# A change to a kernel

A Trainium2 kernel in Tile for eight cores. Each change is traced through the code before it is run; then its result is given, and at the end why.

## The inputs

From the reference program:

~~~python
kernel_name = 'mk_adj_resnorm_d4_adj_r2_aa1e63'
~~~

The reference program's inputs, by name, type and shape, before any split over the cores:

~~~text
x: bfloat16 [2048, 256]
adj: bfloat16 [2048, 2048]
L0_gnn_W: bfloat16 [8, 256, 32]
L0_gnn_b: bfloat16 [8, 32]
L1_gnn_W: bfloat16 [256, 1024]
L1_gnn_a: bfloat16 [4, 512, 1]
L2_gnn_W1: bfloat16 [512, 256]
L2_gnn_b1: bfloat16 [256]
L2_gnn_W2: bfloat16 [512, 256]
L2_gnn_b2: bfloat16 [256]
L3_gnn_W: bfloat16 [256, 256]
~~~

## The kernel

This version passes the check below.

~~~python
import concourse.bass as bass
from concourse import mybir
from concourse.masks import make_identity
BF = mybir.dt.bfloat16
F32 = mybir.dt.float32
ACTF = mybir.ActivationFunctionType
ALU = mybir.AluOpType
ENG = mybir.EngineType
CL = 20.0
LEAD = 3
def input_shard_spec():
    return {"adj": (("core_a", "core_b", "hbm"), None)}
def kernel(tc, ins, outs):
    nc = tc.nc
    out = outs[0]
    groups = [list(range(8))]
    x, adj = ins["x"], ins["adj"]
    W0, b0 = ins["L0_gnn_W"], ins["L0_gnn_b"]
    W1, a1 = ins["L1_gnn_W"], ins["L1_gnn_a"]
    W2a, b2a, W2b, b2b = ins["L2_gnn_W1"], ins["L2_gnn_b1"], ins["L2_gnn_W2"], ins["L2_gnn_b2"]
    W3 = ins["L3_gnn_W"]
    with tc.sbuf_pool(name="sb", bufs=1) as sb, tc.sbuf_pool(name="wk", bufs=2) as wk, \
            tc.psum_pool(name="ps", bufs=1) as ps, \
            tc.manual_schedule(engines={ENG.PE, ENG.DVE, ENG.Activation, ENG.Pool}):
        def bank_a(shape, dt=F32):
            return ps.tile(shape, dt, name="pa", tag="a", bufs=4)
        def bank_t(shape, dt=BF):
            return ps.tile(shape, dt, name="pt", tag="t", bufs=2)
        def bank_y():
            return ps.tile([128, 256], F32, name="py", tag="y", bufs=2)
        a16 = sb.tile([16, 128], BF, name="a16")
        W1_sb = [sb.tile([128, 1024], BF, name=f"W1_sb{k}") for k in range(2)]
        adj_sb = [sb.tile([128, 2, 512], BF, name=f"adj_sb{g}") for g in range(4)]
        x_all = [sb.tile([128, 2, 2, 256], BF, name=f"x_all{g}") for g in range(4)]
        x_own = sb.tile([128, 2, 256], BF, name="x_own")
        W0_sb = [sb.tile([128, 8, 32], BF, name=f"W0_sb{k}") for k in range(2)]
        bias = sb.tile([128, 3, 256], BF, name="bias")
        nc.gpsimd.memset(bias[:], 0.0)
        W2a_sb = sb.tile([128, 4, 256], BF, name="W2a_sb")
        W2b_sb = sb.tile([128, 4, 256], BF, name="W2b_sb")
        W3_sb = sb.tile([128, 2, 256], BF, name="W3_sb")
        adjv = adj[:, :].rearrange("(p b) j -> p b j", b=2)
        xv = x[:, :].rearrange("(r p f) d -> p r f d", r=8, p=128)
        nc.sync.dma_start(out=a16[:], in_=a1[:, :, :].flatten().rearrange("(q d) -> q d", d=128))
        pid = nc.sync.partition_id()
        for g in range(4):
            nc.sync.dma_start(out=adj_sb[g][:], in_=adjv[:, :, g * 512:(g + 1) * 512])
        for g in range(4):
            if g == 2:
                for kc in range(2):
                    nc.sync.dma_start(out=W1_sb[kc][:], in_=W1[kc * 128:(kc + 1) * 128, :])
            if g == 3:
                for kc in range(2):
                    nc.sync.dma_start(out=W0_sb[kc][:], in_=W0[:, kc * 128:(kc + 1) * 128, :].rearrange("h k e -> k h e"))
            nc.sync.dma_start(out=x_all[g][:], in_=xv[:, 2 * g:2 * g + 2])
            if g == 0:
                for n, bsrc in enumerate((b0[:, :].flatten(), b2a[:], b2b[:])):
                    nc.sync.dma_start(out=bias[0:1, n], in_=bsrc.unsqueeze(0))
        nc.sync.dma_start(out=x_own[:], in_=x[bass.ds(pid * 256, 256), :].rearrange("(p f) d -> p f d", f=2))
        nc.scalar.preload_act_table_set("natural_log_exp_and_others")
        ident = sb.tile([128, 128], BF, name="ident")
        make_identity(nc, ident[:])
        junk = sb.tile([128, 512], BF, name="junk")
        nc.vector.memset(junk[:], 0.0)
        ones = sb.tile([128, 128], BF, name="ones")
        nc.vector.memset(ones[:], 1.0)
        eps = sb.tile([128, 1], F32, name="eps")
        nc.vector.memset(eps[:], 1e-5)
        nm256 = sb.tile([128, 128], BF, name="nm256")
        nc.vector.memset(nm256[:], -1.0 / 256)
        one1 = sb.tile([128, 1], F32, name="one1")
        nc.vector.memset(one1[:], 1.0)
        identp = sb.tile([128, 2, 256], BF, name="identp")
        nc.gpsimd.memset(identp[:], 0.0)
        for b in range(2):
            nc.gpsimd.tensor_copy(identp[:, b, b * 128:(b + 1) * 128], ident[:])
        X1 = [sb.tile([128, 136], F32, name=f"X1own{b}") for b in range(2)]
        X1b = [X1[b][:].bitcast(BF) for b in range(2)]
        x1 = [X1b[b][:, 0:256] for b in range(2)]
        E1f = [sb.tile([128, 8, 136], F32, name=f"E1_{b}") for b in range(2)]
        E1 = [E1f[b][:].bitcast(BF) for b in range(2)]
        XH = sb.tile([128, 3, 2, 132], F32, name="XH")
        XHb = XH[:].bitcast(BF)
        EH32 = [None] + [sb.tile([128, 8, 2, 132], F32, name=f"EH{h}") for h in range(1, 4)]
        EH = [None] + [EH32[h][:].bitcast(BF) for h in range(1, 4)]
        nc.gpsimd.memset(XHb[:, :, :, 256:258], 0.0)
        for b in range(2):
            nc.gpsimd.memset(X1[b][:], 0.0)
            nc.gpsimd.memset(X1b[b][:, 256:257], 4.0)
        e2_own = sb.tile([128, 2, 256], BF, name="e2_own")
        e3_own = sb.tile([128, 2, 256], BF, name="e3_own")
        e4_own = sb.tile([128, 2, 256], BF, name="e4_own")
        o_own = sb.tile([128, 2, 256], BF, name="o_own")
        E2 = [sb.tile([128, 8, 256], BF, name=f"E2_{b}") for b in range(2)]
        E3 = [sb.tile([128, 8, 256], BF, name=f"E3_{b}") for b in range(2)]
        E4 = [sb.tile([128, 8, 256], BF, name=f"E4_{b}") for b in range(2)]
        EO = [sb.tile([128, 8, 256], BF, name=f"EO_{b}") for b in range(2)]
        adjT = sb.tile([128, 16, 2, 128], BF, name="adjT")
        eaT = [[sb.tile([128, 4, 256], BF, name=f"eaT{f}_{q}") for q in range(2)] for f in range(2)]
        def warm(n, width=256, early=False):
            pt = bank_y() if early else bank_t([128, 512], F32)
            for _ in range(n):
                nc.tensor.matmul(pt[:, 0:width], lhsT=junk[:, 0:128], rhs=junk[:, 0:width], start=True, stop=True)
        def exchange(pairs):
            with tc.collective(replica_groups=groups, shared_outs=[o[:] for o, _ in pairs], sems=len(pairs)) as cc:
                for sem, (o, i) in zip(cc.sems, pairs):
                    inc = cc.remote_dma_broadcast_einops(o[:], i, remote_sem=sem, repeat="R p f -> S p R f")
                    cc.wait_inc(sem, inc, acquire=[o[:]])
        def agg_mm(accs, src, n, c, extra):
            for dc in range(2):
                nc.tensor.matmul(accs[dc][:], lhsT=src[:, dc * 128:(dc + 1) * 128],
                                 rhs=adjT[:, c].rearrange("p a i -> p (a i)"),
                                 start=(n == 0 and not extra), stop=(n == 15))
        def evac_agg(accs):
            res = wk.tile([128, 2, 256], BF, name="aggT")
            nc.scalar.copy(res[:, 0], accs[0][:])
            nc.vector.tensor_copy(res[:, 1], accs[1][:])
            return res
        def ln_stats(src):
            st = wk.tile([128, 6], F32, name="st", bufs=4)
            mv = wk.tile([128, 2], F32, name="mv", bufs=4)
            lv = wk.tile([128, 1], F32, name="lv", bufs=4)
            rs = wk.tile([128, 1], F32, name="rs", bufs=4)
            nc.vector.bn_stats(st[:], src)
            nc.vector.bn_aggr(mv[:], st[:])
            nc.scalar.activation(lv[:], mv[:, 1:2], ACTF.Ln, bias=eps[:])
            nc.scalar.activation(rs[:], lv[:], ACTF.Exp, scale=-0.5)
            return mv, rs
        def ln_apply(dst, src, mv, rs):
            nc.vector.tensor_scalar(dst, src, mv[:, 0:1], rs[:], ALU.subtract, ALU.mult)
        def transpose_own(dst, src, b):
            pt = bank_t([128, 2, 128])
            for dc in range(2):
                nc.tensor.transpose(pt[:, dc], src[:, b, dc * 128:(dc + 1) * 128], ident[:])
            nc.vector.tensor_copy(dst[:, :, b * 128:(b + 1) * 128], pt[:])
        def adj_tr(g):
            pt = bank_t([128, 4, 2, 128])
            for c in range(4):
                r, f = (4 * g + c) // 2, c % 2
                for b in range(2):
                    nc.tensor.transpose(pt[:, c, b], adj_sb[g][:, b, (r % 2) * 256 + f:(r % 2) * 256 + 256:2], ident[:])
            nc.vector.tensor_copy(adjT[:, 4 * g:4 * g + 4], pt[:])
            for f in range(2):
                nc.scalar.activation(eaT[f][g // 2][:, 2 * (g % 2):2 * (g % 2) + 2],
                                     adjT[:, 4 * g + f:4 * g + 4:2].rearrange("p r a i -> p r (a i)"), ACTF.Exp)
        accs = [bank_a([128, 256]) for _ in range(2)]
        def agg0(g):
            for c in range(4 * g, 4 * g + 4):
                agg_mm(accs, x_all[g][:, (c // 2) % 2, c % 2], c, c, False)
        warm(12, early=True)
        for g in range(4):
            adj_tr(g)
            if g < 2:
                warm(2, early=True)
        aT = sb.tile([128, 16], BF, name="aT")
        bT = sb.tile([128, 2], F32, name="bT")
        pt = bank_t([128, 16])
        nc.tensor.transpose(pt[:], a16[:], ident[0:16, 0:16])
        nc.vector.tensor_copy(aT[:], pt[:])
        agg0(0)
        pt = bank_t([128, 2, 128])
        for dc in range(2):
            nc.tensor.transpose(pt[:, dc], bias[:, 0, dc * 128:(dc + 1) * 128], ident[:])
        nc.vector.tensor_copy(bT[:], pt[:, :, 0])
        agg0(1)
        W1T = sb.tile([128, 2, 8, 128], BF, name="W1T")
        for kc in range(2):
            pt = bank_t([128, 8, 128])
            for q in range(8):
                nc.tensor.transpose(pt[:, q], W1_sb[kc][:, q * 128:(q + 1) * 128], ident[:])
            (nc.vector.tensor_copy if kc else nc.scalar.copy)(W1T[:, kc], pt[:])
        pw = bank_a([128, 2, 4, 2])
        pm = bank_t([128, 8], F32)
        Wa = sb.tile([128, 2, 8], BF, name="Wa")
        Wac = sb.tile([128, 2, 8], BF, name="Wac")
        def wa_mm():
            for kc in range(2):
                for h in range(4):
                    for dc in range(2):
                        nc.tensor.matmul(pw[:, kc, h], lhsT=W1T[:, kc, 2 * h + dc],
                                         rhs=aT[:, 4 * h + dc:4 * h + 4:2], start=(dc == 0), stop=(dc == 1))
            nc.vector.tensor_copy(Wa[:].rearrange("p c (s h) -> p c s h", s=2), pw[:].rearrange("p c h s -> p c s h"))
        W0f = [W0_sb[kc][:].rearrange("p h e -> p (h e)") for kc in range(2)]
        W0T = sb.tile([128, 2, 2, 128], BF, name="W0T")
        Wz = sb.tile([128, 2, 8], BF, name="Wz")
        xbT = sb.tile([128, 2, 256], BF, name="xbT")
        agg0(2)
        wa_mm()
        pt = bank_t([128, 2, 2, 128])
        for kc in range(2):
            for dc in range(2):
                nc.tensor.transpose(pt[:, dc, kc], W0f[kc][:, dc * 128:(dc + 1) * 128], ident[:])
        nc.scalar.copy(W0T[:], pt[:])
        for kc in range(2):
            nc.tensor.matmul(pm[:], lhsT=nm256[:], rhs=Wa[:, kc], start=(kc == 0), stop=(kc == 1))
        for kc in range(2):
            nc.vector.tensor_tensor(Wac[:, kc], Wa[:, kc], pm[:], ALU.add)
        agg0(3)
        aggT = evac_agg(accs)
        pz = bank_a([128, 2, 8])
        for kc in range(2):
            for dc in range(2):
                nc.tensor.matmul(pz[:, kc], lhsT=W0T[:, dc, kc], rhs=Wac[:, dc], start=(dc == 0), stop=(dc == 1))
        ptx = bank_t([128, 2, 2, 128])
        for dc in range(2):
            for b in range(2):
                nc.tensor.transpose(ptx[:, dc, b], x_own[:, b, dc * 128:(dc + 1) * 128], ident[:])
        nc.vector.tensor_copy(Wz[:], pz[:])
        for dc in range(2):
            nc.scalar.activation(xbT[:, dc], ptx[:, dc].rearrange("p b i -> p (b i)"), ACTF.Identity, bias=bT[:, dc:dc + 1])
        ys = [bank_y() for _ in range(2)]
        for b in range(2):
            nc.tensor.matmul(ys[b][:], lhsT=ident[:], rhs=x_own[:, b], start=True, stop=False)
            nc.tensor.matmul(ys[b][:], lhsT=ones[:], rhs=bias[:, 0], start=False, stop=False)
            for kc in range(2):
                nc.tensor.matmul(ys[b][:], lhsT=aggT[:, kc, b * 128:(b + 1) * 128], rhs=W0f[kc], start=False, stop=(kc == 1))
        psd = bank_a([128, 2, 8])
        for b in range(2):
            rows = slice(b * 128, (b + 1) * 128)
            for kc in range(2):
                nc.tensor.matmul(psd[:, b], lhsT=aggT[:, kc, rows], rhs=Wz[:, kc], start=(kc == 0), stop=False)
            for dc in range(2):
                nc.tensor.matmul(psd[:, b], lhsT=xbT[:, dc, rows], rhs=Wac[:, dc], start=False, stop=(dc == 1))
        sd = sb.tile([128, 2, 2, 8], F32, name="sd")
        vp = sb.tile([128, 2, 4], F32, name="vp")
        shl = sb.tile([128, 2, 2, 4], BF, name="shl")
        x1T = sb.tile([128, 2, 256], BF, name="x1T")
        r_bc = sb.tile([128, 4, 256], BF, name="r_bc")
        s_bc = sb.tile([128, 4, 256], F32, name="s_bc")
        nmr = sb.tile([128, 1], F32, name="nmr")
        with tc.collective(replica_groups=groups, shared_outs=[t[:] for t in (*E1f, *EH32[1:])], sems=5) as cc:
            def send(k, dst, src):
                inc = cc.remote_dma_broadcast_einops(dst, src, remote_sem=cc.sems[k], repeat="R p f -> S p R f")
                cc.wait_inc(cc.sems[k], inc, acquire=[dst])
            stt = []
            for b in range(2):
                st = wk.tile([128, 6], F32, name="st", bufs=4)
                mv = wk.tile([128, 2], F32, name="mv", bufs=4)
                nc.vector.bn_stats(st[:], ys[b][:])
                nc.vector.bn_aggr(mv[:], st[:])
                stt.append([mv, wk.tile([128, 1], F32, name="lv", bufs=4), wk.tile([128, 1], F32, name="rs", bufs=4)])
            def rstd(b):
                mv, lv, rs = stt[b]
                nc.scalar.activation(lv[:], mv[:, 1:2], ACTF.Ln, bias=eps[:])
                nc.scalar.activation(rs[:], lv[:], ACTF.Exp, scale=-0.5)
            rstd(0)
            rstd(1)
            for b in range(2):
                mv, lv, rs = stt[b]
                nc.vector.tensor_scalar(sd[:, b, 0], psd[:, b], rs[:], None, ALU.mult)
                nc.vector.tensor_scalar(sd[:, b, 1], sd[:, b, 0], CL, -CL, ALU.min, ALU.max)
                nc.scalar.activation(X1[b][:, 129:130], sd[:, b, 1, 4:5], ACTF.Exp)
                nc.scalar.activation(vp[:, b], sd[:, b, 1, 4:8], ACTF.Exp, scale=0.01)
                if b == 0:
                    nc.vector.tensor_scalar(x1[0], ys[0][:], mv[:, 0:1], rs[:], ALU.subtract, ALU.mult)
                    nc.vector.tensor_scalar(nmr[:], stt[1][0][:, 0:1], stt[1][2][:], -1.0, ALU.mult, ALU.mult)
                else:
                    nc.scalar.activation(x1[1], ys[1][:], ACTF.Identity, bias=nmr[:], scale=rs[:])
                nc.vector.tensor_copy(X1[b][:, 131:133], sd[:, b, :, 4])
                nc.vector.tensor_scalar(X1[b][:, 133:134], sd[:, b, 1, 4:5], 0.01, None, ALU.mult)
                nc.vector.tensor_copy(X1[b][:, 130:131], vp[:, b, 0:1])
                send(b, E1f[b][:], X1[b][:])
            nc.vector.tensor_copy(shl[:, :, 0], sd[:, :, 1, 0:4])
            nc.vector.tensor_tensor(shl[:, :, 1], sd[:, :, 1, 0:4], shl[:, :, 0], ALU.subtract)
            for b in range(2):
                nc.vector.tensor_copy(XH[:, :, b, 130:132], sd[:, b, :, 5:8].rearrange("p t h -> p h t"))
                nc.vector.tensor_scalar(XHb[:, :, b, 256:257], vp[:, b, 1:4].unsqueeze(2), 4.0, None, ALU.mult)
                nc.scalar.activation(XH[:, :, b, 129:130], sd[:, b, 1, 5:8].unsqueeze(2), ACTF.Exp, scale=0.99)
            prs = []
            for hp in range(2):
                pr = bank_a([128, 2, 256])
                for hh in range(2):
                    for b in range(2):
                        for lo in range(2):
                            nc.tensor.matmul(pr[:, hh, b * 128:(b + 1) * 128],
                                             lhsT=shl[:, b, lo, 2 * hp + hh:2 * hp + hh + 1].to_broadcast([128, 128]),
                                             rhs=ident[:], start=(lo == 0), stop=(lo == 1))
                nc.scalar.activation(r_bc[:, 2 * hp:2 * hp + 2], pr[:], ACTF.Exp, scale=0.99)
                nc.vector.tensor_copy(s_bc[:, 2 * hp:2 * hp + 2], pr[:])
                if hp == 0:
                    for b in range(2):
                        pt = bank_t([128, 2, 128])
                        for dc in range(2):
                            nc.tensor.transpose(pt[:, dc], x1[b][:, dc * 128:(dc + 1) * 128], ident[:])
                        nc.vector.tensor_copy(x1T[:, :, b * 128:(b + 1) * 128], pt[:])
            for h in range(1, 4):
                for b in range(2):
                    ph = bank_a([128, 256])
                    for dc in range(2):
                        nc.tensor.matmul(ph[:], lhsT=x1T[:, dc, b * 128:(b + 1) * 128],
                                         rhs=W1_sb[dc][:, h * 256:(h + 1) * 256], start=(dc == 0), stop=(dc == 1))
                    nc.scalar.activation(XHb[:, h - 1, b, 0:256], ph[:], ACTF.Copy, scale=vp[:, b, h:h + 1])
                send(1 + h, EH32[h][:].rearrange("p r f c -> p r (f c)"), XH[:, h - 1].rearrange("p f c -> p (f c)"))
        dg = bank_t([128, 2], F32)
        for b in range(2):
            for c in range(16):
                nc.tensor.matmul(dg[:, b:b + 1], lhsT=adjT[:, c, b], rhs=ones[:, 0:1], start=(c == 0), stop=(c == 15))
        dinv = sb.tile([128, 2], F32, name="dinv")
        nc.scalar.activation(dinv[:], dg[:], ACTF.Ln, bias=one1[:])
        nc.scalar.activation(dinv[:], dinv[:], ACTF.Exp, scale=-0.5)
        y1 = [bank_y() for _ in range(2)]
        for b in range(2):
            nc.tensor.matmul(y1[b][:], lhsT=ident[:], rhs=x1[b], start=True, stop=False)
        def att_mm(h, po, P, k, f, r, n):
            for b in range(2):
                nc.tensor.matmul(po[b][:], lhsT=P[:, k, b * 128:(b + 1) * 128],
                                 rhs=E1[f][:, r, 0:257] if h == 0 else EH[h][:, r, f, 0:257],
                                 start=(n == 0), stop=(n == 15))
        def tail_tr(att):
            attT = wk.tile([128, 2, 2, 128], BF, name="attT", bufs=1)
            pt = bank_t([128, 2, 2, 128])
            for b in range(2):
                for dc in range(2):
                    nc.tensor.transpose(pt[:, b, dc], att[:, b, dc * 128:(dc + 1) * 128], ident[:])
            nc.scalar.copy(attT[:], pt[:])
            return attT
        def tail_mm(h, att):
            for b in range(2):
                if h == 0:
                    for dc in range(2):
                        nc.tensor.matmul(y1[b][:], lhsT=att[:, b, dc], rhs=W1_sb[dc][:, 0:256], start=False, stop=False)
                else:
                    nc.tensor.matmul(y1[b][:], lhsT=ident[:], rhs=att[:, b], start=False, stop=(h == 3))
        Ps, pos, pend = {}, {}, []
        def produce(t):
            h, g = t // 4, t % 4
            f, r0 = g // 2, (4 * g) % 8
            P = Ps[t] = wk.tile([128, 4, 256], BF, name="P", bufs=8)
            for k in (1, 2, 3, 0):
                r = r0 + k
                if k == 1 and g < 3 and (h > 0 or g > 0):
                    tmp = wk.tile([128, 256], F32, name="tmp", bufs=4)
                    if h == 0:
                        nc.scalar.activation(tmp[:], s_bc[:, h], ACTF.Relu, bias=E1f[f][:, r, 132:133])
                        nc.scalar.activation(P[:, k], tmp[:], ACTF.Exp, scale=0.99, bias=E1f[f][:, r, 133:134])
                    else:
                        nc.scalar.activation(tmp[:], s_bc[:, h], ACTF.Relu, bias=EH32[h][:, r, f, 131:132])
                        nc.scalar.activation(P[:, k], tmp[:], ACTF.Exp, scale=0.99)
                elif h == 0:
                    nc.vector.tensor_scalar(P[:, k], r_bc[:, h], E1f[f][:, r, 129:130], E1f[f][:, r, 130:131], ALU.mult, ALU.max)
                else:
                    nc.vector.tensor_scalar(P[:, k], r_bc[:, h], EH32[h][:, r, f, 129:130], 1.0, ALU.mult, ALU.max)
                if k == 3:
                    nc.vector.tensor_tensor(P[:, 2:4], P[:, 2:4], eaT[f][r0 // 4][:, 2:4], ALU.mult)
            (nc.vector if t < 2 else nc.gpsimd).tensor_tensor(P[:, 0:2], P[:, 0:2], eaT[f][r0 // 4][:, 0:2], ALU.mult)
        def mm_pair(t, ks):
            h, g = t // 4, t % 4
            f, r0 = g // 2, (4 * g) % 8
            if h not in pos:
                pos[h] = [bank_a([128, 257]) for _ in range(2)]
            for k in ks:
                for b in range(2):
                    nc.tensor.matmul(pos[h][b][:], lhsT=Ps[t][:, k, b * 128:(b + 1) * 128],
                                     rhs=E1[f][:, r0 + k, 0:257] if h == 0 else EH[h][:, r0 + k, f, 0:257],
                                     start=(g == 0 and k == 2), stop=(g == 3 and k == 1))
        def epilogue(h):
            att = wk.tile([128, 2, 256], BF, name="att")
            for b in range(2):
                rz = wk.tile([128, 1], F32, name="rz", bufs=4)
                nc.vector.reciprocal(rz[:], pos[h][b][:, 256:257])
                nc.scalar.activation(att[:, b], pos[h][b][:, 0:256], ACTF.Copy, scale=rz[:])
            pend.append((h, att))
        for t in range(16 + LEAD):
            if t < 16:
                produce(t)
            if t == 5:
                for wt, src in ((W2a_sb, W2a), (W2b_sb, W2b), (W3_sb, W3)):
                    nc.gpsimd.memset(wt[:, 0, 0:2], 0.0)
                    nc.sync.dma_start(out=wt[:], in_=src[:, :].rearrange("(c k) n -> k c n", k=128))
            c = t - LEAD
            if c >= 0:
                mm_pair(c, (2, 3))
                if c > 0:
                    mm_pair(c - 1, (0, 1))
                    if c % 4 == 0:
                        epilogue(c // 4 - 1)
                if c == 6:
                    pend = [(0, tail_tr(pend.pop()[1]))]
                if c == 8 or c == 10 or c == 14:
                    tail_mm(*pend.pop(0))
        mm_pair(15, (0, 1))
        epilogue(3)
        tail_mm(*pend.pop())
        x2f = sb.tile([128, 2, 256], F32, name="x2f")
        st = [ln_stats(y1[b][:]) for b in range(2)]
        for b in range(2):
            ln_apply(e2_own[:, b], y1[b][:], *st[b])
        exchange([(E2[0], e2_own[:, 0]), (E2[1], e2_own[:, 1])])
        for b in range(2):
            nc.vector.tensor_copy(x2f[:, b], e2_own[:, b])
        order = [(f, r) for f in range(2) for r in range(8)]
        x2T = sb.tile([128, 2, 256], BF, name="x2T")
        for b in range(2):
            transpose_own(x2T, e2_own, b)
        warm(20)
        accs = [bank_a([128, 256]) for _ in range(2)]
        ys = [bank_y() for _ in range(2)]
        for b in range(2):
            nc.tensor.matmul(ys[b][:], lhsT=ones[:], rhs=bias[:, 1], start=True, stop=False)
            for dc in range(2):
                nc.tensor.matmul(ys[b][:], lhsT=x2T[:, dc, b * 128:(b + 1) * 128], rhs=W2a_sb[:, dc], start=False, stop=False)
        for n, (f, r) in enumerate(order):
            agg_mm(accs, E2[f][:, r], n, 2 * r + f, False)
        aggT = evac_agg(accs)
        xh = sb.tile([128, 2, 256], F32, name="xh")
        for b in range(2):
            for dc in range(2):
                nc.tensor.matmul(ys[b][:], lhsT=aggT[:, dc, b * 128:(b + 1) * 128], rhs=W2a_sb[:, 2 + dc], start=False, stop=(dc == 1))
        nc.scalar.activation(e3_own[:, 0], ys[0][:], ACTF.Relu)
        nc.vector.tensor_scalar(e3_own[:, 1], ys[1][:], 0.0, None, ALU.max)
        exchange([(E3[0], e3_own[:, 0]), (E3[1], e3_own[:, 1])])
        hT = sb.tile([128, 2, 256], BF, name="hT")
        for b in range(2):
            transpose_own(hT, e3_own, b)
            nc.vector.tensor_tensor(xh[:, b], e3_own[:, b], x2f[:, b], ALU.add)
        warm(20)
        accs = [bank_a([128, 256]) for _ in range(2)]
        ys = [bank_y() for _ in range(2)]
        for b in range(2):
            nc.tensor.matmul(ys[b][:], lhsT=ones[:], rhs=bias[:, 2], start=True, stop=False)
            for dc in range(2):
                nc.tensor.matmul(ys[b][:], lhsT=hT[:, dc, b * 128:(b + 1) * 128], rhs=W2b_sb[:, dc], start=False, stop=False)
        for n, (f, r) in enumerate(order):
            agg_mm(accs, E3[f][:, r], n, 2 * r + f, False)
        aggT = evac_agg(accs)
        x3f = sb.tile([128, 2, 256], F32, name="x3f")
        y3 = [wk.tile([128, 256], F32, name="y3") for _ in range(2)]
        st = []
        for b in range(2):
            for dc in range(2):
                nc.tensor.matmul(ys[b][:], lhsT=aggT[:, dc, b * 128:(b + 1) * 128], rhs=W2b_sb[:, 2 + dc], start=False, stop=(dc == 1))
            nc.vector.scalar_tensor_tensor(y3[b][:], ys[b][:], 0.0, xh[:, b], ALU.max, ALU.add)
            st.append(ln_stats(y3[b][:]))
        for b in range(2):
            rd = wk.tile([128, 1], F32, name="rd")
            nc.vector.tensor_tensor(rd[:], st[b][1][:], dinv[:, b:b + 1], ALU.mult)
            ln_apply(e4_own[:, b], y3[b][:], st[b][0], rd)
        exchange([(E4[0], e4_own[:, 0]), (E4[1], e4_own[:, 1])])
        for b in range(2):
            ln_apply(x3f[:, b], y3[b][:], *st[b])
        accs = [bank_a([128, 256]) for _ in range(2)]
        for b in range(2):
            for dc in range(2):
                nc.tensor.matmul(accs[dc][:], lhsT=e4_own[:, b, dc * 128:(dc + 1) * 128], rhs=identp[:, b],
                                 start=(b == 0), stop=False)
        warm(20)
        for n, (f, r) in enumerate(order):
            agg_mm(accs, E4[f][:, r], n, 2 * r + f, True)
        aggT = evac_agg(accs)
        st, y4 = [], []
        for b in range(2):
            y = bank_y()
            for dc in range(2):
                nc.tensor.matmul(y[:], lhsT=aggT[:, dc, b * 128:(b + 1) * 128], rhs=W3_sb[:, dc], start=(dc == 0), stop=(dc == 1))
            z = wk.tile([128, 256], F32, name="z")
            nc.scalar.activation(z[:], y[:], ACTF.Relu, scale=dinv[:, b:b + 1])
            y4.append(wk.tile([128, 256], F32, name="y4"))
            nc.vector.tensor_tensor(y4[b][:], z[:], x3f[:, b], ALU.add)
            st.append(ln_stats(y4[b][:]))
        for b in range(2):
            ln_apply(o_own[:, b], y4[b][:], *st[b])
        exchange([(EO[0], o_own[:, 0]), (EO[1], o_own[:, 1])])
        ov = out[:, :].rearrange("(r p f) d -> p r f d", r=8, p=128)
        for b in range(2):
            nc.sync.dma_start(out=ov[:, :, b], in_=EO[b][:])
~~~

## The check

Each version is built for the chip and then run in the instruction-level simulator with its race detector on. The run must end, and the outputs must be finite and agree with the reference within bounds. A version can fail by a data race, a semaphore race, a deadlock, NaN or inf, wrong values, a read of memory that it has not written, or a refusal by the build. The simulator fills memory that was never written with NaN and refuses most reads of bytes that still belong to an earlier tile. Tile gives a tile its slot at its first write; tiles of one tag take their slots in the order in which the code first writes them, while other ready work may be reordered; a deadlock over slots is found when the kernel is built.

## Change 1, to the kernel above

~~~diff
--- before.py
+++ after.py
@@ -8,6 +8,7 @@
 ENG = mybir.EngineType
 CL = 20.0
 LEAD = 3
+WU = 12
 def input_shard_spec():
     return {"adj": (("core_a", "core_b", "hbm"), None)}
 def kernel(tc, ins, outs):
@@ -74,10 +75,10 @@
         nc.gpsimd.memset(identp[:], 0.0)
         for b in range(2):
             nc.gpsimd.tensor_copy(identp[:, b, b * 128:(b + 1) * 128], ident[:])
-        X1 = [sb.tile([128, 136], F32, name=f"X1own{b}") for b in range(2)]
+        X1 = [sb.tile([128, 142], F32, name=f"X1own{b}") for b in range(2)]
         X1b = [X1[b][:].bitcast(BF) for b in range(2)]
         x1 = [X1b[b][:, 0:256] for b in range(2)]
-        E1f = [sb.tile([128, 8, 136], F32, name=f"E1_{b}") for b in range(2)]
+        E1f = [sb.tile([128, 8, 142], F32, name=f"E1_{b}") for b in range(2)]
         E1 = [E1f[b][:].bitcast(BF) for b in range(2)]
         XH = sb.tile([128, 3, 2, 132], F32, name="XH")
         XHb = XH[:].bitcast(BF)
@@ -221,12 +222,15 @@
                 nc.tensor.matmul(psd[:, b], lhsT=aggT[:, kc, rows], rhs=Wz[:, kc], start=(kc == 0), stop=False)
             for dc in range(2):
                 nc.tensor.matmul(psd[:, b], lhsT=xbT[:, dc, rows], rhs=Wac[:, dc], start=False, stop=(dc == 1))
-        sd = sb.tile([128, 2, 2, 8], F32, name="sd")
-        vp = sb.tile([128, 2, 4], F32, name="vp")
+        sdc = sb.tile([128, 2, 8], F32, name="sdc")
+        sdr = [X1[b][:, 130:138] for b in range(2)]
+        vp = [X1[b][:, 138:142] for b in range(2)]
         shl = sb.tile([128, 2, 2, 4], BF, name="shl")
         x1T = sb.tile([128, 2, 256], BF, name="x1T")
         r_bc = sb.tile([128, 4, 256], BF, name="r_bc")
         s_bc = sb.tile([128, 4, 256], F32, name="s_bc")
+        dl = sb.tile([128, 8], F32, name="dl")
+        dl01 = sb.tile([128, 8], F32, name="dl01")
         nmr = sb.tile([128, 1], F32, name="nmr")
         with tc.collective(replica_groups=groups, shared_outs=[t[:] for t in (*E1f, *EH32[1:])], sems=5) as cc:
             def send(k, dst, src):
@@ -245,28 +249,25 @@
                 nc.scalar.activation(rs[:], lv[:], ACTF.Exp, scale=-0.5)
             rstd(0)
             rstd(1)
-            for b in range(2):
+            def x1_apply(b):
                 mv, lv, rs = stt[b]
-                nc.vector.tensor_scalar(sd[:, b, 0], psd[:, b], rs[:], None, ALU.mult)
-                nc.vector.tensor_scalar(sd[:, b, 1], sd[:, b, 0], CL, -CL, ALU.min, ALU.max)
-                nc.scalar.activation(X1[b][:, 129:130], sd[:, b, 1, 4:5], ACTF.Exp)
-                nc.scalar.activation(vp[:, b], sd[:, b, 1, 4:8], ACTF.Exp, scale=0.01)
                 if b == 0:
                     nc.vector.tensor_scalar(x1[0], ys[0][:], mv[:, 0:1], rs[:], ALU.subtract, ALU.mult)
-                    nc.vector.tensor_scalar(nmr[:], stt[1][0][:, 0:1], stt[1][2][:], -1.0, ALU.mult, ALU.mult)
                 else:
                     nc.scalar.activation(x1[1], ys[1][:], ACTF.Identity, bias=nmr[:], scale=rs[:])
-                nc.vector.tensor_copy(X1[b][:, 131:133], sd[:, b, :, 4])
-                nc.vector.tensor_scalar(X1[b][:, 133:134], sd[:, b, 1, 4:5], 0.01, None, ALU.mult)
-                nc.vector.tensor_copy(X1[b][:, 130:131], vp[:, b, 0:1])
+            for b in range(2):
+                mv, lv, rs = stt[b]
+                nc.vector.tensor_scalar(sdr[b], psd[:, b], rs[:], None, ALU.mult)
+                if b == 1:
+                    nc.vector.tensor_scalar(nmr[:], mv[:, 0:1], rs[:], -1.0, ALU.mult, ALU.mult)
+                nc.vector.tensor_scalar(sdc[:, b], sdr[b], CL, -CL, ALU.min, ALU.max)
+                nc.scalar.activation(X1[b][:, 129:130], sdc[:, b, 4:5], ACTF.Exp)
+                nc.scalar.activation(vp[b], sdc[:, b, 4:8], ACTF.Exp, scale=0.01)
+                x1_apply(b)
                 send(b, E1f[b][:], X1[b][:])
-            nc.vector.tensor_copy(shl[:, :, 0], sd[:, :, 1, 0:4])
-            nc.vector.tensor_tensor(shl[:, :, 1], sd[:, :, 1, 0:4], shl[:, :, 0], ALU.subtract)
-            for b in range(2):
-                nc.vector.tensor_copy(XH[:, :, b, 130:132], sd[:, b, :, 5:8].rearrange("p t h -> p h t"))
-                nc.vector.tensor_scalar(XHb[:, :, b, 256:257], vp[:, b, 1:4].unsqueeze(2), 4.0, None, ALU.mult)
-                nc.scalar.activation(XH[:, :, b, 129:130], sd[:, b, 1, 5:8].unsqueeze(2), ACTF.Exp, scale=0.99)
-            prs = []
+            nc.vector.tensor_copy(shl[:, :, 0], sdc[:, :, 0:4])
+            nc.vector.tensor_tensor(shl[:, :, 1], sdc[:, :, 0:4], shl[:, :, 0], ALU.subtract)
+            warm(WU)
             for hp in range(2):
                 pr = bank_a([128, 2, 256])
                 for hh in range(2):
@@ -276,108 +277,120 @@
                                              lhsT=shl[:, b, lo, 2 * hp + hh:2 * hp + hh + 1].to_broadcast([128, 128]),
                                              rhs=ident[:], start=(lo == 0), stop=(lo == 1))
                 nc.scalar.activation(r_bc[:, 2 * hp:2 * hp + 2], pr[:], ACTF.Exp, scale=0.99)
-                nc.vector.tensor_copy(s_bc[:, 2 * hp:2 * hp + 2], pr[:])
+                if hp == 1:
+                    nc.scalar.copy(s_bc[:, 2 * hp:2 * hp + 2], pr[:])
                 if hp == 0:
                     for b in range(2):
                         pt = bank_t([128, 2, 128])
                         for dc in range(2):
                             nc.tensor.transpose(pt[:, dc], x1[b][:, dc * 128:(dc + 1) * 128], ident[:])
                         nc.vector.tensor_copy(x1T[:, :, b * 128:(b + 1) * 128], pt[:])
-            for h in range(1, 4):
+                    nc.vector.tensor_copy(s_bc[:, 0:2], pr[:])
+            for b in range(2):
+                nc.vector.tensor_copy(XH[:, :, b, 131:132], sdc[:, b, 5:8].unsqueeze(2))
+                nc.vector.tensor_scalar(XHb[:, :, b, 256:257], vp[b][:, 1:4].unsqueeze(2), 4.0, None, ALU.mult)
+                nc.scalar.activation(XH[:, :, b, 129:130], sdc[:, b, 5:8].unsqueeze(2), ACTF.Exp, scale=0.99)
+            def head_rows(h):
                 for b in range(2):
                     ph = bank_a([128, 256])
                     for dc in range(2):
                         nc.tensor.matmul(ph[:], lhsT=x1T[:, dc, b * 128:(b + 1) * 128],
                                          rhs=W1_sb[dc][:, h * 256:(h + 1) * 256], start=(dc == 0), stop=(dc == 1))
-                    nc.scalar.activation(XHb[:, h - 1, b, 0:256], ph[:], ACTF.Copy, scale=vp[:, b, h:h + 1])
+                    nc.scalar.activation(XHb[:, h - 1, b, 0:256], ph[:], ACTF.Copy, scale=vp[b][:, h:h + 1])
                 send(1 + h, EH32[h][:].rearrange("p r f c -> p r (f c)"), XH[:, h - 1].rearrange("p f c -> p (f c)"))
-        dg = bank_t([128, 2], F32)
-        for b in range(2):
-            for c in range(16):
-                nc.tensor.matmul(dg[:, b:b + 1], lhsT=adjT[:, c, b], rhs=ones[:, 0:1], start=(c == 0), stop=(c == 15))
-        dinv = sb.tile([128, 2], F32, name="dinv")
-        nc.scalar.activation(dinv[:], dg[:], ACTF.Ln, bias=one1[:])
-        nc.scalar.activation(dinv[:], dinv[:], ACTF.Exp, scale=-0.5)
-        y1 = [bank_y() for _ in range(2)]
-        for b in range(2):
-            nc.tensor.matmul(y1[b][:], lhsT=ident[:], rhs=x1[b], start=True, stop=False)
-        def att_mm(h, po, P, k, f, r, n):
-            for b in range(2):
-                nc.tensor.matmul(po[b][:], lhsT=P[:, k, b * 128:(b + 1) * 128],
-                                 rhs=E1[f][:, r, 0:257] if h == 0 else EH[h][:, r, f, 0:257],
-                                 start=(n == 0), stop=(n == 15))
-        def tail_tr(att):
-            attT = wk.tile([128, 2, 2, 128], BF, name="attT", bufs=1)
-            pt = bank_t([128, 2, 2, 128])
-            for b in range(2):
-                for dc in range(2):
-                    nc.tensor.transpose(pt[:, b, dc], att[:, b, dc * 128:(dc + 1) * 128], ident[:])
-            nc.scalar.copy(attT[:], pt[:])
-            return attT
-        def tail_mm(h, att):
-            for b in range(2):
-                if h == 0:
+            head_rows(1)
+            dg = bank_t([128, 2], F32)
+            for b in range(2):
+                for c in range(16):
+                    nc.tensor.matmul(dg[:, b:b + 1], lhsT=adjT[:, c, b], rhs=ones[:, 0:1], start=(c == 0), stop=(c == 15))
+            dinv = sb.tile([128, 2], F32, name="dinv")
+            nc.scalar.activation(dinv[:], dg[:], ACTF.Ln, bias=one1[:])
+            nc.scalar.activation(dinv[:], dinv[:], ACTF.Exp, scale=-0.5)
+            y1 = [bank_y() for _ in range(2)]
+            for b in range(2):
+                nc.tensor.matmul(y1[b][:], lhsT=ident[:], rhs=x1[b], start=True, stop=False)
+            def att_mm(h, po, P, k, f, r, n):
+                for b in range(2):
+                    nc.tensor.matmul(po[b][:], lhsT=P[:, k, b * 128:(b + 1) * 128],
+                                     rhs=E1[f][:, r, 0:257] if h == 0 else EH[h][:, r, f, 0:257],
+                                     start=(n == 0), stop=(n == 15))
+            def tail_tr(att):
+                attT = wk.tile([128, 2, 2, 128], BF, name="attT", bufs=1)
+                pt = bank_t([128, 2, 2, 128])
+                for b in range(2):
                     for dc in range(2):
-                        nc.tensor.matmul(y1[b][:], lhsT=att[:, b, dc], rhs=W1_sb[dc][:, 0:256], start=False, stop=False)
-                else:
-                    nc.tensor.matmul(y1[b][:], lhsT=ident[:], rhs=att[:, b], start=False, stop=(h == 3))
-        Ps, pos, pend = {}, {}, []
-        def produce(t):
-            h, g = t // 4, t % 4
-            f, r0 = g // 2, (4 * g) % 8
-            P = Ps[t] = wk.tile([128, 4, 256], BF, name="P", bufs=8)
-            for k in (1, 2, 3, 0):
-                r = r0 + k
-                if k == 1 and g < 3 and (h > 0 or g > 0):
-                    tmp = wk.tile([128, 256], F32, name="tmp", bufs=4)
+                        nc.tensor.transpose(pt[:, b, dc], att[:, b, dc * 128:(dc + 1) * 128], ident[:])
+                nc.scalar.copy(attT[:], pt[:])
+                return attT
+            def tail_mm(h, att):
+                for b in range(2):
                     if h == 0:
-                        nc.scalar.activation(tmp[:], s_bc[:, h], ACTF.Relu, bias=E1f[f][:, r, 132:133])
-                        nc.scalar.activation(P[:, k], tmp[:], ACTF.Exp, scale=0.99, bias=E1f[f][:, r, 133:134])
+                        for dc in range(2):
+                            nc.tensor.matmul(y1[b][:], lhsT=att[:, b, dc], rhs=W1_sb[dc][:, 0:256], start=False, stop=False)
                     else:
-                        nc.scalar.activation(tmp[:], s_bc[:, h], ACTF.Relu, bias=EH32[h][:, r, f, 131:132])
-                        nc.scalar.activation(P[:, k], tmp[:], ACTF.Exp, scale=0.99)
-                elif h == 0:
-                    nc.vector.tensor_scalar(P[:, k], r_bc[:, h], E1f[f][:, r, 129:130], E1f[f][:, r, 130:131], ALU.mult, ALU.max)
-                else:
-                    nc.vector.tensor_scalar(P[:, k], r_bc[:, h], EH32[h][:, r, f, 129:130], 1.0, ALU.mult, ALU.max)
-                if k == 3:
-                    nc.vector.tensor_tensor(P[:, 2:4], P[:, 2:4], eaT[f][r0 // 4][:, 2:4], ALU.mult)
-            (nc.vector if t < 2 else nc.gpsimd).tensor_tensor(P[:, 0:2], P[:, 0:2], eaT[f][r0 // 4][:, 0:2], ALU.mult)
-        def mm_pair(t, ks):
-            h, g = t // 4, t % 4
-            f, r0 = g // 2, (4 * g) % 8
-            if h not in pos:
-                pos[h] = [bank_a([128, 257]) for _ in range(2)]
-            for k in ks:
-                for b in range(2):
-                    nc.tensor.matmul(pos[h][b][:], lhsT=Ps[t][:, k, b * 128:(b + 1) * 128],
-                                     rhs=E1[f][:, r0 + k, 0:257] if h == 0 else EH[h][:, r0 + k, f, 0:257],
-                                     start=(g == 0 and k == 2), stop=(g == 3 and k == 1))
-        def epilogue(h):
-            att = wk.tile([128, 2, 256], BF, name="att")
-            for b in range(2):
-                rz = wk.tile([128, 1], F32, name="rz", bufs=4)
-                nc.vector.reciprocal(rz[:], pos[h][b][:, 256:257])
-                nc.scalar.activation(att[:, b], pos[h][b][:, 0:256], ACTF.Copy, scale=rz[:])
-            pend.append((h, att))
-        for t in range(16 + LEAD):
-            if t < 16:
-                produce(t)
-            if t == 5:
-                for wt, src in ((W2a_sb, W2a), (W2b_sb, W2b), (W3_sb, W3)):
-                    nc.gpsimd.memset(wt[:, 0, 0:2], 0.0)
-                    nc.sync.dma_start(out=wt[:], in_=src[:, :].rearrange("(c k) n -> k c n", k=128))
-            c = t - LEAD
-            if c >= 0:
-                mm_pair(c, (2, 3))
-                if c > 0:
-                    mm_pair(c - 1, (0, 1))
-                    if c % 4 == 0:
-                        epilogue(c // 4 - 1)
-                if c == 6:
-                    pend = [(0, tail_tr(pend.pop()[1]))]
-                if c == 8 or c == 10 or c == 14:
-                    tail_mm(*pend.pop(0))
+                        nc.tensor.matmul(y1[b][:], lhsT=ident[:], rhs=att[:, b], start=False, stop=(h == 3))
+            Ps, pos, pend = {}, {}, []
+            def produce(t):
+                h, g = t // 4, t % 4
+                f, r0 = g // 2, (4 * g) % 8
+                if t == 2:
+                    nc.vector.tensor_scalar(dl[:], E1f[1][:, :, 134], CL, -CL, ALU.min, ALU.max)
+                    nc.vector.tensor_scalar(dl01[:], dl[:], 0.01, None, ALU.mult)
+                P = Ps[t] = wk.tile([128, 4, 256], BF, name="P", bufs=8)
+                for k in (1, 2, 3, 0):
+                    r = r0 + k
+                    if k == 1 and (g < 3 if h > 0 else g >= 2):
+                        tmp = wk.tile([128, 256], F32, name="tmp", bufs=4)
+                        if h == 0:
+                            nc.scalar.activation(tmp[:], s_bc[:, h], ACTF.Relu, bias=dl[:, r:r + 1])
+                            nc.scalar.activation(P[:, k], tmp[:], ACTF.Exp, scale=0.99, bias=dl01[:, r:r + 1])
+                        else:
+                            nc.scalar.activation(tmp[:], s_bc[:, h], ACTF.Relu, bias=EH32[h][:, r, f, 131:132])
+                            nc.scalar.activation(P[:, k], tmp[:], ACTF.Exp, scale=0.99)
+                    elif h == 0:
+                        nc.vector.tensor_scalar(P[:, k], r_bc[:, h], E1f[f][:, r, 129:130], E1f[f][:, r, 138:139], ALU.mult, ALU.max)
+                    else:
+                        nc.vector.tensor_scalar(P[:, k], r_bc[:, h], EH32[h][:, r, f, 129:130], 1.0, ALU.mult, ALU.max)
+                    if k == 3:
+                        nc.vector.tensor_tensor(P[:, 2:4], P[:, 2:4], eaT[f][r0 // 4][:, 2:4], ALU.mult)
+                (nc.vector if t < 2 else nc.gpsimd).tensor_tensor(P[:, 0:2], P[:, 0:2], eaT[f][r0 // 4][:, 0:2], ALU.mult)
+            def mm_pair(t, ks):
+                h, g = t // 4, t % 4
+                f, r0 = g // 2, (4 * g) % 8
+                if h not in pos:
+                    pos[h] = [bank_a([128, 257]) for _ in range(2)]
+                for k in ks:
+                    for b in range(2):
+                        nc.tensor.matmul(pos[h][b][:], lhsT=Ps[t][:, k, b * 128:(b + 1) * 128],
+                                         rhs=E1[f][:, r0 + k, 0:257] if h == 0 else EH[h][:, r0 + k, f, 0:257],
+                                         start=(g == 0 and k == 2), stop=(g == 3 and k == 1))
+            def epilogue(h):
+                att = wk.tile([128, 2, 256], BF, name="att")
+                for b in range(2):
+                    rz = wk.tile([128, 1], F32, name="rz", bufs=4)
+                    nc.vector.reciprocal(rz[:], pos[h][b][:, 256:257])
+                    nc.scalar.activation(att[:, b], pos[h][b][:, 0:256], ACTF.Copy, scale=rz[:])
+                pend.append((h, att))
+            for t in range(16 + LEAD):
+                if t == 1 or t == 3:
+                    head_rows(2 + t // 2)
+                if t < 16:
+                    produce(t)
+                if t == 5:
+                    for wt, src in ((W2a_sb, W2a), (W2b_sb, W2b), (W3_sb, W3)):
+                        nc.gpsimd.memset(wt[:, 0, 0:2], 0.0)
+                        nc.sync.dma_start(out=wt[:], in_=src[:, :].rearrange("(c k) n -> k c n", k=128))
+                c = t - LEAD
+                if c >= 0:
+                    mm_pair(c, (2, 3))
+                    if c > 0:
+                        mm_pair(c - 1, (0, 1))
+                        if c % 4 == 0:
+                            epilogue(c // 4 - 1)
+                    if c == 6:
+                        pend = [(0, tail_tr(pend.pop()[1]))]
+                    if c == 8 or c == 10 or c == 14:
+                        tail_mm(*pend.pop(0))
         mm_pair(15, (0, 1))
         epilogue(3)
         tail_mm(*pend.pop())
~~~

### Trace

1. Hunks in order.
   - `WU = 12` is added.
   - `X1` and `E1f` grow from 136 to 142 F32 columns.
   - `sd` and `vp` go. `sdc` [128,2,8] is new, and `sdr[b]` and `vp[b]` become views of `X1[b]`, columns 130:138 and 138:142. `dl` and `dl01` [128,8] are new.
   - The LN/score loop is rewritten: the copies to X1 columns 130..133 go, and `nmr` moves to b == 1.
   - `shl` reads `sdc`. `warm(WU)` takes a tag "t" bank.
   - The `s_bc` copy is split between the vector and scalar engines.
   - The `XH` side writes move after the `pr` loop, and 130:132 becomes 131:132.
   - `head_rows(h)` is called for 1, then at t == 1 and t == 3. `dg`, `y1` and the attention loop move inside the collective.
   - `produce` uses `dl`, `dl01` and column 138, and its k == 1 condition changes.

2. X1 layout. BF columns 0:256 are F32 0:128. BF 256 is the 4.0 in F32 column 128, column 129 is `exp(d)`, 130:138 is raw s and d, and 138:142 is `exp(0.01 d)`, which ends exactly at 142. `nc.gpsimd.memset(X1[b][:], 0.0)` covers the wider tile, so the high half of column 128 is also written before `send(b, E1f[b][:], X1[b][:])`. Source and destination rows are both 142 wide. This side closes. Growth is 192 bytes per E1f tile, so no space sum is needed.

3. Does column 134 carry d of head 0? `sdr` starts at 130 and index 4 is the first d, so 134 is right. `E1f[1][:, :, 134]` is [128,8], clipped into `dl`. The old code sent the clipped value and 0.01 times it; `dl` and `dl01` reproduce both. Column 138 is `vp[0]`, formerly column 130. The values agree.

4. Is `dl` read before it is written, or for the wrong f? For h = 0 the condition is `g >= 2`, so t = 2 gives f = 1, r = 1, and t = 3 gives f = 1, r = 5. `dl` is written at the head of `produce(2)` from E1f[1], the same f. At t = 0 and 1, k = 1 takes the vector branch. For h > 0 the condition is g < 3, as before. Closed by `if t == 2:` preceding the first use.

5. Score loop, b = 0 then 1. `sdr[0]` reads PSUM `psd` with one pointer scalar and writes SBUF. `sdc` is clipped from it, two activations write 129 and 138:142, and `x1_apply` writes columns 0:128. For b = 1, `nmr` is written from `stt[1]` before the scalar activation that reads it. Both operands exist because `bn_aggr` and `rstd(1)` ran earlier. Tile orders these cross-engine accesses by its tile history. Closed.

6. PSUM slots.
   - Tag "t": `ptx`, the `warm` bank, two x1T `pt` banks, `dg`, then `tail_tr`. Each is consumed before a third is needed.
   - Tag "a" has four: `psd`, `pr`, `pr`, then `ph` pairs. `head_rows(2)` at t = 1 and `head_rows(3)` at t = 3 first write their `ph` before `pos[0]` is first written in `mm_pair(0)` at t = 3, and each `ph` is freed by its scalar activation, which depends on neither `pos` nor a later tile.
   - Tag "y": the old `ys` is read by `x1_apply` before `y1` is written.
   
   No cycle appears.

7. Could moving the attention inside the collective make cores wait on each other? Each send k has its own `cc.sems[k]`. Send 3 (h = 2) at t = 1 depends on local x1T and at most on arrivals of sends 0..2, which every core issues earlier. Send 4 at t = 3 stands likewise, and EH32[3] is first read at t = 12. The order is the same on all eight cores, so no circular wait follows. Readers are gated by `cc.wait_inc(..., acquire=[dst])`, issued before them. The builder's treatment of reads inside the context is not printed.

8. `s_bc[:, 0:2]` is now copied after the x1T copies, and `pr` of hp = 0 stays held until then. The hp = 1 half is copied on the scalar engine. Both halves are written before `produce(2)` reads `s_bc`. Legal PSUM reads by VectorE and ScalarE; the Trainium skill's PSUM page wants same-bank accesses by two engines kept apart, and Tile serializes those. Closed.

9. XH has 132 F32 columns per (h, b). Who writes each?
   - 0:128: `XHb[:, h - 1, b, 0:256]` in `head_rows`.
   - 128: `nc.gpsimd.memset(XHb[:, :, :, 256:258], 0.0)` and then the 4·vp write to BF 256.
   - 129: the `ACTF.Exp` activation.
   - 131: `nc.vector.tensor_copy(XH[:, :, b, 131:132], sdc[:, b, 5:8].unsqueeze(2))`.
   - 130: the removed line wrote `XH[:, :, b, 130:132]` with raw and clipped d. The new line starts at 131, so no line writes column 130.

10. Is column 130 covered by a wider memset? Only X1 has a whole-tile memset; XH's covers BF 256:258, which is F32 column 128 alone. `XH` comes from the bufs=1 pool with its own name, so no earlier tenant under that name fills it. Column 130 is therefore unwritten, in 3 heads × 2 blocks × 128 partitions.

11. Is it read? `send(1 + h, ..., XH[:, h - 1].rearrange("p f c -> p (f c)"))` reads all 264 words per partition, including words 130 and 262. First met at `head_rows(1)`. The simulator holds NaN in those bytes.

12. Does the NaN reach arithmetic? EH32 readers use 129:130, 131:132 and BF 0:257; none uses 130. The output would stay finite if the transfer itself were allowed to carry these bytes. The remaining question is whether a DMA read of unwritten bytes counts. The check names "a read of memory that it has not written" as a failure without excepting transfers, and the send is such a read on every schedule.

13. Weighing: slots, semaphores, values and shapes close. The certain defect is the unwritten word 130 of each XH row, read by the first head broadcast. The forecast is a failure as a read of never-written memory; the doubt is whether a broadcast whose bad word nobody consumes is flagged.

Verdict before the run: it reads memory that it has not written, or goes out of bounds (chance of passing: 22 in 100).

### Result

The version read memory that it had not written, or went out of bounds.

~~~text
concourse.bass_interp.WorkerFailure: Worker process crashed during simulation: 8 (exit code 1)
Worker 8 raised RuntimeError: Attempt to read data for sbuf tensor XH_167 (id: 35) accessed memory that's partially uninitialized
~~~

## Trying a fix

Steps 9 to 11 found this fault: the "partially uninitialized" tensor XH_167 is XH, and the unwritten part is word 130 of each row, read by the send of XH. A repair can fill that word before `head_rows(1)`; widening the existing memset covers all six rows.

~~~diff
--- before.py
+++ after.py
@@ -85,5 +85,5 @@
         EH32 = [None] + [sb.tile([128, 8, 2, 132], F32, name=f"EH{h}") for h in range(1, 4)]
         EH = [None] + [EH32[h][:].bitcast(BF) for h in range(1, 4)]
-        nc.gpsimd.memset(XHb[:, :, :, 256:258], 0.0)
+        nc.gpsimd.memset(XHb[:, :, :, 256:262], 0.0)
         for b in range(2):
             nc.gpsimd.memset(X1[b][:], 0.0)
~~~

BF 256:262 is words 128, 129 and 130, so with words 0:128 and 131 written later every one of the 132 words is filled before a send. The later writes to BF 256 and word 129 overlap the memset and are ordered after it by Tile. No space changes. The remaining doubt is a second fault hidden behind the stopped run, such as a race in the attention code now inside the collective. Chance of passing: 87 in 100.

The patched version passed the check.

The run confirms that filling word 130 removes the read of unwritten memory, and that no further fault was hidden behind it under this check; the patched version was not run on a chip. The patch cures the fault and keeps the change whole. Its price is one word per row that is still sent and that nobody reads. The copy into `XH` could instead write words 130:132 again, but its source would then need two columns per head, since `sdc[:, b, 5:8].unsqueeze(2)` has one; that form was not run.

## Why change 1 failed

The rule comes from the check and the message: a read of unwritten memory by a send such as this one fails, whether or not the word is used afterwards. Before the change the copy into `XH[:, :, b, 130:132]` gave word 130 a writer, so the short memset was enough.

On a chip the stale words would be carried into `EH32` column 130 and read by nobody: readers use 129:130, 131:132 and BF 0:257. Only the checker objects (not run on a chip).

The trace in hindsight. The forecast was right. Steps 9 to 11 decided it.

Step 6 is false in "Each is consumed before a third is needed": the `warm` bank has no reader at all, so nothing consumes it. Its slot is released after its matmuls. The tag "t" list is in the right order as far as it goes; `transpose_own` and further `warm` banks follow `tail_tr`.

Step 7 rested on unseen builder treatment of reads inside the collective; the patched version keeps that structure and passed, so the doubt is settled for the check. Step 12's doubt, whether a broadcast of a word nobody consumes is flagged, is settled by the message.

To carry over. When a change drops a column from a packed row that is sent whole, list the writer of every word up to the row's declared width; a word that no reader uses still fails this check when the send reads it.
